# A change to a kernel

A Trainium2 kernel in raw Bass. Each change is traced through the code before it is run; then its result is given, and at the end why.

## The inputs

From the reference program:

~~~python
kernel_name = 'mk_sandwich_d1_jaxref_r8_3e604d'
~~~

The reference program's inputs, by name, type and shape:

~~~text
L0_attn_x: float32 [16, 512, 128]
L0_attn_Wr: float32 [128, 128]
L0_attn_Wk: float32 [128, 128]
L0_attn_Wv: float32 [128, 128]
L0_attn_Wo: float32 [128, 128]
L0_attn_r_mu: float32 [128]
L0_attn_k_mu: float32 [128]
L0_attn_v_mu: float32 [128]
L0_attn_w: float32 [128]
L0_attn_u: float32 [128]
L0_ffn_gate_W: float32 [8, 128]
L0_ffn_w1_e: float32 [8, 128, 512]
L0_ffn_w3_e: float32 [8, 128, 512]
L0_ffn_w2_e: float32 [8, 512, 128]
L0_ffn_w1_s: float32 [8, 128, 64]
L0_ffn_w3_s: float32 [8, 128, 64]
L0_ffn_w2_s: float32 [8, 64, 128]
~~~

## The kernel

This version passes the check below. Parts that the changes do not touch are left out, as marked.

~~~python
from contextlib import ExitStack
import concourse.bass as bass
from concourse import mybir
F32 = mybir.dt.float32
F32R = mybir.dt.float32r
BF16 = mybir.dt.bfloat16
I32 = mybir.dt.int32
ALU = mybir.AluOpType
ACT = mybir.ActivationFunctionType
AX_X = mybir.AxisListType.X
P = 128
EPS = 1e-5
LOWEST = -3.0e38
CONSTS = 21
def wait(eng, sem, value):
    if isinstance(value, int) and value <= 0:
        return
    eng.wait_ge(sem, value)
class Own:
    def __init__(self, eng, sem, per, step, passed=None):
        self.eng, self.sem, self.per, self.base, self.n, self.passed = eng, sem, per, step * per, 0, passed
    def did(self, ins):
        self.n += 1
        ins.then_inc(self.sem, 1)
    def settle(self):
        self.eng.wait_ge(self.sem, self.base + self.n)
        if self.passed is not None:
            self.eng.sem_inc(self.passed, 1)
    def end(self):
        assert self.n == self.per, (self.n, self.per)
def pipeline(eng, count, skew, step, turn=2, new_turn=lambda: None):
    first, last = skew + skew % 2 + 2, count - count % 2
    last -= (last - first) % turn
    for t in range(first):
        step(t, t % turn, t // turn)
    with eng.Fori(0, (last - first) // turn) as i:
        new_turn()
        for n in range(first, first + turn):
            step(turn * i + n, n % turn, i + n // turn)
    new_turn()
    for t in range(last, count + skew):
        step(t, t % turn, t // turn)
def within(t, count):
    return not isinstance(t, int) or 0 <= t < count
def wait_turns(eng, sems, amount, n, at):
    if isinstance(n, int):
        wait(eng, sems[at], amount * (n // len(sems)))
    else:
        eng.wait_ge(sems[at], amount // len(sems) * (n - at))
def build(nc, x_d, Wr_d, Wk_d, Wv_d, Wo_d, rmu_d, kmu_d, vmu_d, w_d, u_d,
          gate_d, w1_d, w3_d, w2_d, w1s_d, w3s_d, w2s_d, out_d):
    NB, T, D = x_d.shape
    E, _, F = w1_d.shape
    NS, _, FS = w1s_d.shape
    J = T // P
    C = F // P
    SEL = 2
    TOK = NB * T
    GROUPS = [(0, 1), (1, 4)] + [(b, b + 4) for b in range(4, NB, 4)]
    SPLITS = 2 * E + 2
# ... lines 61 to 64 left out
    XW = D + 2
# ... lines 66 to 72 left out
    with ExitStack() as ctx:
        def sb(name, shape, dt=F32):
            return ctx.enter_context(nc.sbuf_tensor(name, shape, dt))
        def sem(name):
            return ctx.enter_context(nc.semaphore(name))
        def sem2(name):
            return [sem(name + "_even"), sem(name + "_odd")]
        bank = [ctx.enter_context(nc.psum_tensor(f"bank{n}", [P, 512], F32)) for n in range(8)]
# ... lines 81 to 91 left out
        gateT = sb("gateT", [P, E])
# ... lines 93 to 99 left out
        ident = sb("ident", [P, P])
# ... lines 101 to 109 left out
        xT = sb("xT", [P, 2, T + 2])
# ... lines 111 to 120 left out
        an = sb("an", [P, J, D])
        xf = sb("xf", [P, 2, J, XW])
        xfT = sb("xfT", [P, 2, T])
# ... lines 124 to 127 left out
        st3 = sb("st3", [P, J, 6])
        mv3 = sb("mv3", [P, 2, J, 2])
        veps3, nmean3 = sb("veps3", [P, 2, J]), sb("nmean3", [P, 2, J])
        rstd3, nbias3 = sb("rstd3", [P, 2, J]), sb("nbias3", [P, 2, J])
# ... lines 132 to 134 left out
        rstd2, nbias2 = sb("rstd2", [P, J]), sb("nbias2", [P, J])
        lmax = sb("lmax", [P, J])
        ldiff = sb("ldiff", [P, J, E])
        expl = sb("expl", [P, 2, J * E])
# ... lines 139 to 176 left out
        sg = xT[:, 0, 0:F]
        h = ek
        hT = th
        ys = sb("ys", [P, 2, D])
        yrow = sb("yrow", [P, 4], I32)
        fxT = xfT
        fxTh, fxTl = w13h[:, 0, :, :], w13l[:, 0, :, :]
        fsg = ek
        fh = enk
        y2 = w2[:, 0:4, :, :].rearrange("p (q n) c d -> p q (n c d)", q=2).rearrange("p q (j n) -> p q j n", j=J)
        acc, acc2, fn = xn, ekcnt[:, :, :].rearrange("p q (j d) -> p q j d", d=D), xT[:, 0, 0:J * D].rearrange("p (j d) -> p j d", d=D)
        res = y
        consts, consts0 = sem("consts"), sem("consts0")
# ... lines 190 to 196 stand in the diff
        ln2_stats, ln2_rstd = sem("ln2_stats"), sem("ln2_rstd")
        xn_ready, xT_psum, xT_ready = sem("xn_ready"), sem("xT_psum"), sem("xT_ready")
        rk_psum, v_psum, exps_ready = sem("rk_psum"), sem("v_psum"), sem("exps_ready")
        ekcnt_ready, y_ready, attn_psum, an_ready = sem("ekcnt_ready"), sem("y_ready"), sem("attn_psum"), sem("an_ready")
        xf_ready, xfT_psum, xfT_ready = sem("xf_ready"), sem("xfT_psum"), sem("xfT_ready")
        logits_psum, ldiff_ready, expl_ready = sem("logits_psum"), sem("ldiff_ready"), sem("expl_ready")
        both_ready, rank_psum, idx_ready = sem("both_ready"), sem("rank_psum"), sem("idx_ready")
        pads_ready, table_ready = sem("pads_ready"), sem("table_ready")
        padded, padded_unused = sem("padded"), sem("padded_unused")
        xs_in, ys_out = [sem(f"xs_in{n}") for n in range(4)], sem2("ys_out")
        xsT_psum, xsTh_ready, xsT_ready = sem("xsT_psum"), sem("xsTh_ready"), sem("xsT_ready")
        g_psum, u_psum, silu_ready, h_ready = sem("g_psum"), sem("u_psum"), sem("silu_ready"), sem("h_ready")
        hT_psum, hT_ready, y_psum, ys_ready = sem("hT_psum"), sem("hT_ready"), sem("y_psum"), sem("ys_ready")
        yrow_ready = sem("yrow_ready")
        f_in, y2_in, out_done = sem2("f_in"), sem2("y2_in"), sem2("out_done")
        fxTh_ready, fxT_ready = sem("fxTh_ready"), sem("fxT_ready")
# ... lines 213 to 219 stand in the diff
        ps_xT, ps_xfT, ps_r, ps_k, ps_attn, ps_small = (bank[n] for n in (0, 1, 2, 3, 6, 7))
        ps_v = (bank[4], bank[5])
        ps_logits = ps_small[:, 0:J * E]
        ps_rank = ps_small[:, J * E:2 * J * E]
        ps_total = ps_small[:, 2 * J * E:2 * J * E + E]
        ps_xsT, ps_g, ps_u, ps_hT, ps_y = (bank[n] for n in (0, 1, 2, 3, 4))
        ps_fg, ps_fu, ps_sh = bank[0:2], bank[2:4], bank[4:6]
        def xcols(b):
            v = x_all[:, b, :] if isinstance(b, int) else x_all[:, bass.ds(b, 1), :].rearrange("p a n -> p (a n)")
            return v.rearrange("p (j d) -> p j d", d=D)
        def weight(n):
            half = E // 2
            raw_w = stage[:, n // half % 2, n % half, :]
            if n >= 2 * E:
# ... lines 234 to 242 stand in the diff
        def _(sp):
            for n, wd in enumerate((Wr_d, Wk_d, Wv_d, Wo_d)):
                sp.dma_start(raw[:, n, :], wd).then_inc(w_small, 16)
            sp.dma_start(xcols(0), x_t[0]).then_inc(x_in[0], 16)
            sp.dma_start(gate_raw[:, :], gate_d).then_inc(w_small, 16)
            for n, vd in enumerate((rmu_d, kmu_d, vmu_d)):
                sp.dma_start(mu[:, n:n + 1], vd.rearrange("(d a) -> d a", a=1)).then_inc(w_small, 16)
            sp.dma_start(wvec[:, :], w_d.rearrange("(d a) -> d a", a=1)).then_inc(w_small, 16)
            sp.dma_start(uvec[:, :], u_d.rearrange("(d a) -> d a", a=1)).then_inc(w_small, 16)
            def load_x(g):
                for b in range(*GROUPS[g]):
                    sp.dma_start(xcols(b), x_t[b]).then_inc(x_in[g], 16)
            def load_w13(n):
                wait(sp, lo_ready, E // 2 * (n - 1))
                if n == 4:
                    for k, wd in enumerate((w1s_d, w3s_d)):
                        sp.dma_start(stage[:, n % 2, k, :].rearrange("p (n f) -> p n f", f=FS), wd.rearrange("n d f -> d n f"))\
                          .then_inc(w13_in[n], 16)
                else:
# ... lines 262 to 281 stand in the diff
                sp.dma_start(xs_d[bass.ds(row, P), :], zrow[:, :]).then_inc(padded, 16)
            sp.wait_ge(table_ready, 1)
            for q in range(2):
                sp.wait_ge(scattered[q], NB // 2 * SEL * J * 16)
            sp.wait_ge(padded, E * 16)
            sp.wait_ge(padded_unused, 16)
            def load_slot(k, at, turn):
                if within(k, SLOTS):
                    wait(sp, xsT_psum, k - 3)
                    wait(sp, yrow_ready, k - 3)
                    row = sp.value_load(slot_row[0:1, k:k + 1] if isinstance(k, int) else slot_row[0:1, bass.ds(k, 1)],
                                        min_val=0, max_val=ROWS - P)
                    sp.dma_start(xs[:, at, :], xs_d[bass.ds(row, P), :]).then_inc(xs_in[at], 16)
            pipeline(sp, SLOTS, 4, load_slot, turn=4)
            for q in range(2):
                sp.wait_ge(xfT_out[q], NB // 2 * 16)
            def carry(n, par, half):
                if within(n, NB):
                    wait(sp, fxT_ready, n - 1)
                    sp.dma_start(fxT[:, par, :], xfT_d[n * P:(n + 1) * P, :] if isinstance(n, int)
                                 else xfT_d[bass.ds(n * P, P), :]).then_inc(f_in[par], 16)
                if isinstance(n, int) and n == 1:
                    for q in range(2):
                        sp.wait_ge(ys_out[q], SLOTS // 2 * 16)
                b = n - 1
                if within(b, NB):
                    wait(sp, shared_used, b - 1)
                    src = ys_t[b] if isinstance(b, int) else ys_t[bass.ds(b, 1)].rearrange("a p j d -> p (a j) d")
                    sp.dma_start(y2[:, 1 - par, :, :], src).then_inc(y2_in[1 - par], 16)
                o = n - 4
                if within(o, NB):
                    sp.wait_ge(res_ready, o + 1)
                    dst = out_t[o] if isinstance(o, int) else out_t[bass.ds(o, 1)].rearrange("a p j d -> p (a j) d")
                    sp.dma_start(dst, res[:, par, :].rearrange("p (j d) -> p j d", d=D)).then_inc(out_done[par], 16)
            pipeline(sp, NB, 4, carry)
            for q in range(2):
                sp.wait_ge(out_done[q], NB // 2 * 16)
        @block.gpsimd
        def _(pool):
            g = nc.gpsimd
            g.memset(ident[:, :], 0.0).then_inc(consts0, 1)
# ... lines 323 to 342 left out
            for q in range(2):
                numbers(xf[:, q, :, D], [[2 * P, J]], base=2 * T * (q - 2), per_partition=2)
            pool.wait_ge(consts0, 2)
            const(g.affine_select(out=ident[:, :], in_=ident[:, :], compare_op=ALU.not_equal, fill=1.0, base=0,
# ... lines 347 to 353 left out
            def rsqrt(me, stats_sem, count, ve, nm, rs, nb, done, width):
                pool.wait_ge(stats_sem, count)
                pool.sem_inc(pool_passed, 1)
                me.did(g.tensor_tensor(rs, ve, mhalf[:, 0:width], ALU.pow))
                me.settle()
                g.tensor_tensor(nb, nm, rs, ALU.mult).then_inc(done, 1)
                me.end()
            def rsqrt1(g):
                tiles = slice(GROUPS[g][0] * J, GROUPS[g][1] * J)
                rsqrt(Own(pool, own["pool1"], 1, g, pool_passed), ln1_stats, g + 1,
                      veps1[:, tiles], nmean1[:, tiles], rstd1[:, tiles], nbias1[:, tiles], ln1_rstd,
# ... lines 365 to 399 stand in the diff
                pool.indirect_dma_start(ys_d[:, :], bass.IndirectOffsetOnAxis(ap=yrow[:, at:at + 1], axis=0),
                                        ys[:, at % 2, :], None, bounds_check=SEL * TOK - 1, oob_is_err=False)\
                    .then_inc(ys_out[at % 2], 16)
            pipeline(pool, SLOTS, 0, spread, turn=4)
            def last_norm(b, par, half):
                if within(b, NB):
                    rsqrt(Own(pool, own["poolf"], 1, b, pool_passed), fstats, b + 1,
                          veps2[:, :], nmean2[:, :], rstd2[:, :], nbias2[:, :], frstd, J)
            pipeline(pool, NB, 0, last_norm)
        @block.scalar
        def _(act):
            s = nc.scalar
            act.wait_ge(w_small, 160)
            s.activation(eu[:, :], uvec[:, :], ACT.Exp).then_inc(setup_act, 1)
            act.wait_ge(setup_dve, 2)
            s.activation(decay[:, :], wfull[:, :], ACT.Exp, scale=-1.0).then_inc(setup_act, 1)
            s.activation(grow[:, :], wfull[:, :], ACT.Exp).then_inc(setup_act, 1)
            act.wait_ge(consts, CONSTS)
            def tiles_of(small, b):
                return small[:, b * J:(b + 1) * J] if isinstance(b, int) else small[:, bass.ds(b * J, J)]
            def norm(dst, src, rs, nb):
                for j in range(J):
# ... lines 422 to 438 stand in the diff
                    wait(act, ekcnt_ready, m - 1)
                    s.activation(th[:, par, :], ps_r[:, :], ACT.Tanh, scale=0.5)
                    s.activation(enk[:, par, :], ps_k[:, :], ACT.Exp, scale=-1.0)
# ... lines 442 to 469 stand in the diff
                if within(k - 4, SLOTS):
                    act.wait_ge(yrow_ready, k - 3)
                    wait_turns(act, ys_out, 16, k - 4, par)
                    act.wait_ge(y_psum, k - 3)
                    s.activation(ys[:, par, :], ps_y[:, 0:D], ACT.Copy).then_inc(ys_ready, 1)
                if within(k - 3, SLOTS):
                    wait(act, y_psum, k - 4)
                    act.wait_ge(hT_psum, k - 2)
                    s.activation(hT[:, 1 - par, :], ps_hT[:, :], ACT.Copy).then_inc(hT_ready, 1)
                if within(k - 1, SLOTS):
                    wait(act, h_ready, k - 1)
                    act.wait_ge(g_psum, k)
                    s.activation(sg, ps_g[:, :], ACT.Silu).then_inc(silu_ready, 1)
                if within(k, SLOTS):
                    wait(act, u_psum, k - 1)
                    act.wait_ge(xsT_psum, k + 1)
                    s.activation(xsTh[:, par, :], ps_xsT[:, 0:P], ACT.Copy).then_inc(xsTh_ready, 1)
            pipeline(act, SLOTS, 4, tile)
            act.wait_ge(h_ready, SLOTS)
            act.wait_ge(hT_psum, SLOTS)
            def shared(t, par, half):
                m, r = t - 1, t - 3
                def silu(c):
                    if within(m, NB):
                        act.wait_ge(fgu_psum, C * m + (c + 1))
                        wait(act, fh_ready, C * m + (c - 1))
                        s.activation(fsg[:, c % 2, :], ps_fg[c % 2][:, :], ACT.Silu).then_inc(fsilu, 1)
                def part(js):
                    if within(r, NB):
                        for j in js:
                            last = s.activation(fn[:, j, :], acc2[:, 1 - par, j, :], ACT.Identity,
                                                bias=nbias2[:, j:j + 1], scale=rstd2[:, j:j + 1])
                        return last
                silu(0)
                if within(r, NB):
                    act.wait_ge(frstd, r + 1)
                    wait(act, res_ready, r)
                part(range(0, J // 2))
                silu(1)
                last = part(range(J // 2, J))
                if within(r, NB):
                    last.then_inc(fn_ready, 1)
                silu(2)
                if within(t, NB):
                    act.wait_ge(f_in[par], 16 * half + 16)
                    wait(act, fgu_psum, C * (t - 1))
                    s.activation(fxTh[:, par, :], fxT[:, par, :], ACT.Copy).then_inc(fxTh_ready, 1)
                silu(3)
            pipeline(act, NB, 3, shared)
        @block.tensor
        def _(pe):
            p = nc.tensor
            pe.wait_ge(w_small, 160)
            pe.wait_ge(consts, CONSTS)
            for n in range(4):
                p.transpose(bank[0][:, n * P:(n + 1) * P], raw[:, n, :], ident[:, :])
# ... lines 526 to 532 stand in the diff
                if within(m, NB):
                    pe.wait_ge(xT_ready, m + 1)
                    wait(pe, exps_ready, m)
                    project(0, ps_r)
                    project(1, ps_k).then_inc(rk_psum, 1)
                if within(c, NB):
# ... lines 539 to 545 stand in the diff
                    wait(pe, an_ready, b)
                    for j in range(J):
                        last = p.matmul(ps_attn[:, j * P:(j + 1) * P], y[:, 1 - par, j * P:(j + 1) * P], woT[:, :],
                                        start=True, stop=True)
                    last.then_inc(attn_psum, 1)
                if within(c, NB):
# ... lines 552 to 558 stand in the diff
                    wait(pe, y_ready, m - 1)
                    project(2, ps_v[par]).then_inc(v_psum, 1)
                if within(a, NB):
                    pe.wait_ge(xn_ready, a + 1)
                    wait(pe, xT_ready, a)
                    for j in range(J):
                        last = p.transpose(ps_xT[:, j * P:(j + 1) * P], xn[:, j, :], ident[:, :])
                    last.then_inc(xT_psum, 1)
                if within(c, NB):
                    pe.wait_ge(both_ready, c + 1)
                    p.matmul(ps_rank, upper[:, :], both[:, :], start=True, stop=False)
                    for j in range(1, J):
                        p.matmul(ps_rank[:, j * E:J * E], ones[:, :], both[:, 0:(J - j) * E], start=False, stop=(j == J - 1))
# ... lines 572 to 578 stand in the diff
                p.matmul(dst, lh, rl, start=False, stop=False)
                return p.matmul(dst, lh, rh, start=False, stop=True)
            pe.wait_ge(w_big, 32)
            pe.wait_ge(lo_ready, 2 * E)
            pe.wait_ge(table_ready, 1)
            def expert(k):
                return pe.value_load(slot_ei[0:1, k:k + 1] if isinstance(k, int) else slot_ei[0:1, bass.ds(k, 1)],
                                     min_val=0, max_val=E - 1)
            known = []
            def tile(k, at, turn):
# ... lines 589 to 593 left out
                if within(k - 3, SLOTS):
                    wait(pe, h_ready, k - 2)
                    for c in range(C):
                        last = p.transpose(ps_hT[:, c * P:(c + 1) * P], h[:, q, c * P:(c + 1) * P], ident[:, :])
                    last.then_inc(hT_psum, 1)
                if within(k - 1, SLOTS):
                    if isinstance(k, int) and k == 1:
# ... lines 601 to 604 left out
                if within(k, SLOTS):
                    pe.wait_ge(xs_in[at], 16 * turn + 16)
                    p.transpose(ps_xsT[:, 0:P], xs[:, at, 0:D], ident[:, :]).then_inc(xsT_psum, 1)
                if within(k - 1, SLOTS):
                    up(ps_u, 1).then_inc(u_psum, 1)
                if within(k - 3, SLOTS):
                    e3 = known[-3] if len(known) >= 3 else expert(k - 3)
                    pe.wait_ge(hT_ready, k - 2)
                    for c in range(C):
                        last = p.matmul(ps_y[:, 0:D], hT[:, q, c * P:(c + 1) * P],
                                        w2[:, bass.ds(e3, 1), c, :].rearrange("p a d -> p (a d)"),
                                        start=(c == 0), stop=(c == C - 1))
                    last.then_inc(y_psum, 1)
# ... lines 618 to 620 left out
            def shared(m, par, half):
                def up(c):
                    wait(pe, fh_ready, C * m + (c - 1))
                    x = (fxTh[:, par, :], fxTl[:, par, :])
                    for n, dst in enumerate((ps_fg, ps_fu)):
                        last = split(dst[c % 2][:, :], (sh_h[:, n, c * P:(c + 1) * P], sh_l[:, n, c * P:(c + 1) * P]), x)
                    last.then_inc(fgu_psum, 1)
                def down(b, q, c):
                    pe.wait_ge(fh_ready, C * b + (c + 1))
                    if c == 0:
                        wait(pe, shared_used, b - 1)
                    for j in range(J):
                        last = p.matmul(ps_sh[q][:, j * P:(j + 1) * P], fh[:, c % 2, j * P:(j + 1) * P], w2s[:, c, :],
                                        start=(c == 0 and j == 0), stop=(c == C - 1), skip_group_check=True)
                    last.then_inc(down_done, 1)
# ... lines 636 to 646 left out
        def _(dve):
            v = nc.vector
            stats1 = Own(dve, own["stats1"], NB * J + len(GROUPS), 0)
            def first_stats(g):
                start, stop = GROUPS[g]
                dve.wait_ge(x_in[g], 16 * (stop - start))
                dve.sem_inc(dve_passed, 1)
                for b in range(start, stop):
                    for j in range(J):
                        stats1.did(v.bn_stats(st1[:, (b - start) * J + j, :], xcols(b)[:, j, :]))
                stats1.settle()
                dve.sem_inc(dve_passed, 1)
                for n in range((stop - start) * J):
                    last = v.bn_aggr(mv1[:, start * J + n, :], st1[:, n, :])
                stats1.did(last)
                stats1.settle()
                tiles = slice(start * J, stop * J)
                v.tensor_scalar(veps1[:, tiles], mv1[:, tiles, 1], EPS, None, ALU.add)
                v.tensor_scalar(nmean1[:, tiles], mv1[:, tiles, 0], -1.0, None, ALU.mult).then_inc(ln1_stats, 1)
# ... lines 666 to 670 left out
            v.tensor_scalar(wfull[:, :], wfull[:, :], wvec[:, 0:1], None, ALU.add).then_inc(setup_dve, 1)
            v.tensor_scalar(omu[:, :], mu[:, :], -1.0, 1.0, ALU.mult, ALU.add).then_inc(setup_dve, 1)
            dve.wait_ge(setup_dve, 3)
            dve.wait_ge(turned, 1)
            for n in range(3):
                src = bank[0][:, n * P:(n + 1) * P]
                v.tensor_scalar(mix_w[:, n, 0, :], src, mu[:, n:n + 1], None, ALU.mult).then_inc(setup_dve, 1)
                v.tensor_scalar(mix_w[:, n, 1, :], src, omu[:, n:n + 1], None, ALU.mult).then_inc(setup_dve, 1)
            v.tensor_scalar(woT[:, :], bank[0][:, 3 * P:4 * P], 0.5, None, ALU.mult).then_inc(setup_dve, 1)
            v.tensor_copy(gateT[:, :], bank[1][:, 0:E]).then_inc(setup_dve, 1)
            dve.wait_ge(setup_act, 3)
# ... lines 682 to 695 stand in the diff
                logits = ps_logits.rearrange("p (j e) -> p j e", e=E)
                best = xf[:, cp, :, D + 1]
                def low(n):
                    hi, lo, raw_w = weight(n)
                    dve.wait_ge(hi_ready, n + 1)
                    v.tensor_tensor(lo, raw_w, hi.bitcast(F32), ALU.subtract).then_inc(lo_ready, 1)
                def m_ekv():
                    dve.wait_ge(v_psum, m + 1)
                    mix_next.did(v.tensor_tensor(ekv[:, :], ps_v[par][:, :], ek[:, par, :], ALU.mult))
                def m_bprev():
                    dve.wait_ge(exps_ready, m + 1)
                    mix_next.did(v.tensor_tensor_scan(Bprev[:, 2:T], grow[:, 1:T - 1], enk[:, par, 1:T - 1], 0.0,
                                                      ALU.mult, ALU.add))
                def m_vb():
                    mix.settle()
                    mix.did(v.tensor_tensor(vb[:, :], ekv[:, :], Bprev[:, :], ALU.mult))
                def m_aprev():
                    mix.did(v.tensor_tensor_scan(Aprev[:, 2:T], decay[:, 1:T - 1], ekv[:, 1:T - 1], 0.0,
                                                 ALU.mult, ALU.add))
                def m_cnt():
                    mix.settle()
                    dve.wait_ge(ekcnt_ready, b + 1)
                    mix.did(v.tensor_tensor(vb[:, :], vb[:, :], ekcnt[:, bp, :], ALU.add))
                def m_wkv():
                    mix.settle()
                    mix.did(v.scalar_tensor_tensor(out=vb[:, :], in0=vb[:, :], scalar=eu[:, 0:1], in1=Aprev[:, :],
                                                   op0=ALU.mult, op1=ALU.add))
                def m_y():
                    mix.settle()
                    mix.end()
                    wait(dve, attn_psum, b - 1)
                    v.scalar_tensor_tensor(out=y[:, bp, :], in0=th[:, bp, :], scalar=1.0, in1=vb[:, :],
                                           op0=ALU.add, op1=ALU.mult).then_inc(y_ready, 1)
                def l_stats(j):
                    if j == 0:
                        dve.wait_ge(attn_psum, b + 1)
                        dve.sem_inc(dve_passed, 1)
                    ln2.did(v.bn_stats(st2[:, j, :], ps_attn[:, j * P:(j + 1) * P]))
                def l_aggr():
                    ln2.settle()
                    dve.sem_inc(dve_passed, 1)
                    for j in range(J):
                        last = v.bn_aggr(mv2[:, j, :], st2[:, j, :])
                    ln2.did(last)
                def l_done():
                    ln2.settle()
                    ln2.end()
                    wait(dve, an_ready, b)
                    v.tensor_scalar(veps2[:, :], mv2[:, :, 1], EPS, None, ALU.add)
                    v.tensor_scalar(nmean2[:, :], mv2[:, :, 0], -1.0, None, ALU.mult).then_inc(ln2_stats, 1)
                def r_max():
                    dve.wait_ge(logits_psum, c + 1)
                    route.did(v.tensor_reduce(lmax[:, :], logits, AX_X, ALU.max))
                def r_diff():
                    route.settle()
                    wait(dve, expl_ready, c)
                    v.tensor_tensor(ldiff[:, :, :], logits, over(lmax[:, :]), ALU.subtract).then_inc(ldiff_ready, 1)
# ... lines 753 to 756 left out
                def r_best():
                    route.settle()
                    wait_turns(dve, scattered, SEL * J * 16, c, cp)
# ... lines 760 to 767 left out
                def r_rmax():
                    route.settle()
                    route.did(v.tensor_reduce(rmax[:, :], rest[:, :, :], AX_X, ALU.max))
                def r_cand2():
                    route.settle()
                    route.did(v.tensor_tensor(cand2[:, :, :], rest[:, :, :], over(rmax[:, :]), ALU.is_equal))
                def r_cand3():
                    route.settle()
                    route.did(v.tensor_tensor(cand3[:, :, :], cand2[:, :, :], first[:, :, :], ALU.mult))
                def r_best2():
                    route.settle()
                    route.did(v.tensor_reduce(cbest2[:, :], cand3[:, :, :], AX_X, ALU.max))
                def r_two():
                    route.settle()
                    route.did(v.tensor_tensor(two, cand3[:, :, :], over(cbest2[:, :]), ALU.is_equal))
                def r_both():
                    route.settle()
                    route.end()
                    v.tensor_tensor(both[:, :], chosen[:, 0, :], chosen[:, 1, :], ALU.add).then_inc(both_ready, 1)
                def twice(x):
                    return x.rearrange("p (a n) -> p a n", a=1).to_broadcast([P, SEL, J * E])
                def p_gates():
# ... lines 790 to 792 left out
                    place.did(v.tensor_reduce(zsum[:, :], expl[:, cp, :].rearrange("p (j e) -> p j e", e=E), AX_X, ALU.add))
                    place.did(v.tensor_scalar(xf[:, cp, :, D], xf[:, cp, :, D], float(2 * 2 * T), None, ALU.add))
                def p_sums():
                    place.settle()
                    place.did(v.tensor_reduce(gsum[:, :, :].rearrange("p k j -> p (k j)"), pickedg[:, :, :], AX_X, ALU.add))
                    place.did(v.reciprocal(zinv[:, :], zsum[:, :]))
                def p_rank():
                    dve.wait_ge(rank_psum, c + 1)
                    place.did(v.tensor_tensor(rank[:, :, :], ps_rank.rearrange("p (j e) -> p j e", e=E),
                                              nextrow[:, :].rearrange("p (a e) -> p a e", a=1).to_broadcast([P, J, E]),
                                              ALU.add))
                def p_gates2():
                    place.settle()
                    place.did(v.tensor_tensor(nextrow[:, :], ps_total, nextrow[:, :], ALU.add))
                    eight = slice(c * 8, c * 8 + 8) if isinstance(c, int) else bass.ds(c * 8, 8)
                    place.did(v.scalar_tensor_tensor(
                        out=gates_all[:, eight].rearrange("p (k j) -> p k j", k=SEL), in0=gsum[:, :, :], scalar=0.5,
                        in1=zinv[:, :].rearrange("p (a j) -> p a j", a=1).to_broadcast([P, SEL, J]),
                        op0=ALU.mult, op1=ALU.mult))
                def p_pick():
                    place.did(v.tensor_tensor(picked[:, :, :].rearrange("p (k j) e -> p k (j e)", k=SEL), chosen[:, :, :],
                                              twice(rank[:, :, :].rearrange("p j e -> p (j e)")), ALU.mult))
                def p_rows():
                    place.settle()
                    place.did(v.tensor_reduce(posf[:, :], picked[:, :, :], AX_X, ALU.add))
                    place.settle()
# ... lines 819 to 870 stand in the diff
                dc.settle()
            dve.wait_ge(own["place"], NB * 10)
            v.tensor_copy(nextrow_i[:, :], nextrow[:, :]).then_inc(pads_ready, 1)
            dve.wait_ge(w_big, 32)
            dc.did(v.tensor_scalar(w2s[:, :, :], w2s[:, :, :], 0.5 / NS, None, ALU.mult))
            do(v.tensor_tensor(tcount[:, :], nextrow[:, :], region0[:, :], ALU.subtract))
            do(v.tensor_tensor(tedge[:, :, :],
                               tcount[:, :].rearrange("p (e a) -> p e a", a=1).to_broadcast([P, E, TOK // P]),
                               edge0[:, :].rearrange("p (a n) -> p a n", a=1).to_broadcast([P, E, TOK // P]), ALU.is_gt))
            do(v.tensor_reduce(tnum[:, :], tedge[:, :, :], AX_X, ALU.add))
            dc.did(v.tensor_tensor_scan(tend[:, :], one8[:, :], tnum[:, :], 0.0, ALU.mult, ALU.add))
            do(v.tensor_scalar(tjump[:, :], tnum[:, :], -float(P), float(REGION), ALU.mult, ALU.add))
# ... lines 883 to 885 left out
            dc.did(v.tensor_reduce(slot_n[:, :], past[:, :, :].rearrange("p e n -> p n e"), AX_X, ALU.add))
            do(v.tensor_tensor(pastj[:, :, :], past[:, :, :],
                               tjump[:, :].rearrange("p (e a) -> p e a", a=1).to_broadcast([P, E, SLOTS]), ALU.mult))
            dc.did(v.tensor_reduce(slot_r[:, :], pastj[:, :, :].rearrange("p e n -> p n e"), AX_X, ALU.add))
            do(v.tensor_scalar(slot_e[:, :], slot_n[:, :], float(E - 1), None, ALU.min))
            do(v.tensor_scalar(slot_ne[:, :], slot_e[:, :], -1.0, float(E), ALU.mult, ALU.add))
            dc.end()
            v.tensor_copy(slot_ei[:, :], slot_e[:, :])
            v.scalar_tensor_tensor(out=slot_row[:, :], in0=slotno[:, :], scalar=float(P), in1=slot_r[:, :],
                                   op0=ALU.mult, op1=ALU.add).then_inc(table_ready, 1)
            def tile(k, at, turn):
# ... lines 897 to 901 left out
                if within(k - 1, SLOTS):
                    wait(dve, hT_psum, k - 2)
                    dve.wait_ge(silu_ready, k)
                    dve.wait_ge(u_psum, k)
                    v.tensor_tensor(h[:, 1 - par, :], ps_u[:, :], sg, ALU.mult).then_inc(h_ready, 1)
                if within(k, SLOTS):
# ... lines 908 to 911 left out
                    v.scalar_tensor_tensor(out=yrow[:, at:at + 1], in0=xs[:, at, D + 1:D + 2], scalar=ne,
                                           in1=xs[:, at, D:D + 1], op0=ALU.not_equal, op1=ALU.add).then_inc(yrow_ready, 1)
            pipeline(dve, SLOTS, 4, tile, turn=4)
            dve.wait_ge(ys_ready, SLOTS)
            def combine(t, par, half):
                m, b, r = t - 1, t - 2, t - 3
                acc_own = Own(dve, own["acc"], 3 * J + 1, b)
                has_b = within(b, NB)
# ... lines 920 to 922 left out
                def hidden(c):
                    if within(m, NB):
                        dve.wait_ge(fsilu, C * m + (c + 1))
                        wait(dve, down_done, C * m + (c - 1))
# ... lines 927 to 929 left out
                if has_b:
                    dve.wait_ge(down_done, C * (b + 1))
                    dve.wait_ge(y2_in[par], 8 * (b - par) + 16 if not isinstance(b, int) else 16 * (b // 2) + 16)
# ... lines 933 to 936 left out
                if has_b:
                    acc_own.settle()
                    wait(dve, fn_ready, b - 1)
# ... lines 940 to 943 left out
                if has_b:
                    acc_own.settle()
                    dve.sem_inc(dve_passed, 1)
# ... lines 947 to 958 left out
                if has_b:
                    acc_own.settle()
                    dve.sem_inc(dve_passed, 1)
                    for j in range(J):
                        last = v.bn_aggr(mv2[:, j, :], st2[:, j, :])
# ... lines 964 to 966 left out
                    wait(dve, fn_ready, b)
                    v.tensor_scalar(veps2[:, :], mv2[:, :, 1], EPS, None, ALU.add).then_inc(shared_used, 1)
                    v.tensor_scalar(nmean2[:, :], mv2[:, :, 0], -1.0, None, ALU.mult).then_inc(fstats, 1)
# ... lines 970 to 991 left out
~~~

## The check

Each version is built for the chip and then run in the instruction-level simulator with its race detector on. The run must end, and the outputs must be finite and agree with the reference within bounds. A version can fail by a data race, a semaphore race, a deadlock, NaN or inf, wrong values, a read of memory that it has not written, or a refusal by the build. The simulator fills memory that was never written with NaN and refuses most reads of bytes that still belong to an earlier tile. The race detector takes semaphore waits and drains, with what follows from them, as order. Queue order serves between TensorE's matmuls and transposes, except in the row-tile case below; on another engine it does not order a compute instruction's write after an earlier compute instruction's read, whatever the distance. It also counts as data races, when nothing orders them, two engines on one PSUM bank and 32-partition quadrant, reads included; two matmuls from different row tiles of one tiling mode into one bank and quadrant; and two Pool instructions in which different Q7 cores both read or both write the same 16 partitions, the cores being counted from each operand's start partition. A wait on an engine's compute instruction covers its earlier compute instructions. Most reads of SBUF or PSUM bytes last written under another tensor's name are refused, padding included.

## Change 1, to the kernel above

~~~diff
--- before.py
+++ after.py
@@ -190,7 +190,7 @@
         w_small, w_big = sem("w_small"), sem("w_big")
         turned, setup_act, setup_dve = sem("turned"), sem("setup_act"), sem("setup_dve")
         x_in, w13_in = [sem(f"x_in{n}") for n in range(len(GROUPS))], [sem(f"w13_in{n}") for n in range(5)]
-        xfT_out, scattered = sem2("xfT_out"), sem2("scattered")
+        xfT_out, scattered, residual_done = sem2("xfT_out"), sem2("scattered"), sem("residual_done")
         hi_ready, lo_ready = sem("hi_ready"), sem("lo_ready")
         ln1_stats, ln1_rstd = sem("ln1_stats"), sem("ln1_rstd")
         ln3_stats, ln3_rstd = sem("ln3_stats"), sem("ln3_rstd")
@@ -213,7 +213,7 @@
         fgu_psum, fsilu, fh_ready = sem("fgu_psum"), sem("fsilu"), sem("fh_ready")
         down_done, shared_used = sem("down_done"), sem("shared_used")
         fstats, frstd, fn_ready, res_ready = sem("fstats"), sem("frstd"), sem("fn_ready"), sem("res_ready")
-        own = {k: sem("own_" + k) for k in ("stats1", "ln3", "mix", "ln2", "res", "route", "place", "table", "pool1", "pool3", "pool2",
+        own = {k: sem("own_" + k) for k in ("stats1", "ln3", "mix", "ln2", "route", "place", "table", "pool1", "pool3", "pool2",
                                             "acc", "fln", "poolf")}
         act_passed, pool_passed, dve_passed = sem("act_passed"), sem("pool_passed"), sem("dve_passed")
         block = ctx.enter_context(nc.Block())
@@ -234,9 +234,9 @@
                 return sh_h[:, n - 2 * E, :], sh_l[:, n - 2 * E, :], raw_w
             return w13h[:, n % E, n // E, :], w13l[:, n % E, n // E, :], raw_w
         def first_groups(t):
-            return {0: [1], 1: [2], 3: [3], 4: [4]}.get(t, []) if isinstance(t, int) else []
+            return {0: [1], 1: [2, 3], 2: [4]}.get(t, []) if isinstance(t, int) else []
         def splits(t):
-            return {1: range(0, SPLITS // 2), 2: range(SPLITS // 2, SPLITS)}.get(t, ()) if isinstance(t, int) else ()
+            return {1: range(0, E), 2: range(E, 2 * E), 3: range(2 * E, SPLITS)}.get(t, ()) if isinstance(t, int) else ()
         def group_of(b):
             return sum(b >= end for _, end in GROUPS)
         @block.sync
@@ -262,20 +262,20 @@
                     some = slice(n % 2 * (E // 2), (n % 2 + 1) * (E // 2))
                     sp.dma_start(stage[:, n % 2, :, :], (w3_d if n // 2 else w1_d)[some].rearrange("e d f -> d e f"))\
                       .then_inc(w13_in[n], 16)
-            for load, n in ((load_x, 1), (load_w13, 0), (load_w13, 1), (load_x, 2), (load_x, 3), (load_x, 4),
-                            (load_w13, 2), (load_w13, 3), (load_w13, 4)):
+            for load, n in ((load_x, 1), (load_w13, 0), (load_w13, 1), (load_x, 2), (load_x, 3),
+                            (load_w13, 2), (load_x, 4), (load_w13, 3), (load_w13, 4)):
                 load(n)
             sp.wait_ge(lo_ready, SPLITS)
             sp.dma_start(w2[:, :, :, :], w2_d.rearrange("e (c f) d -> f e c d", f=P)).then_inc(w_big, 16)
             sp.dma_start(w2s[:, :, :], w2s_d.rearrange("n f d -> (n f) d").rearrange("(c f) d -> f c d", f=P))\
               .then_inc(w_big, 16)
             def mix(t, par, half):
-                c = t - 4
+                c = t - 5
                 if within(c, NB):
                     sp.wait_ge(xfT_ready, c + 1)
                     sp.dma_start(xfT_d[c * P:(c + 1) * P, :] if isinstance(c, int) else xfT_d[bass.ds(c * P, P), :],
-                                 xfT[:, par, :]).then_inc(xfT_out[par], 16)
-            pipeline(sp, NB, 4, mix)
+                                 xfT[:, 1 - par, :]).then_inc(xfT_out[1 - par], 16)
+            pipeline(sp, NB, 5, mix)
             sp.wait_ge(pads_ready, 1)
             for e in range(E):
                 row = sp.value_load(nextrow_i[0:1, e:e + 1], min_val=0, max_val=E * REGION - P)
@@ -365,35 +365,33 @@
                       tiles.stop - tiles.start)
             rsqrt1(0)
             def step(t, par, half):
-                m, b, c, d = t - 2, t - 3, t - 4, t - 5
-                q = 1 - par
-                def scatter(k, js, q):
-                    for j in js:
+                m, b, r, c, d = t - 2, t - 3, t - 4, t - 5, t - 6
+                def scatter(k, q):
+                    for j in range(J):
                         pool.indirect_dma_start(
                             xs_d[:, :], bass.IndirectOffsetOnAxis(ap=idx[:, q, k * J + j:k * J + j + 1], axis=0),
                             xf[:, q, j, :], None).then_inc(scattered[q], 16)
+                if within(d, NB):
+                    scatter(1, par)
+                if within(r, NB):
+                    rsqrt(Own(pool, own["pool3"], 1, r, pool_passed), ln3_stats, r + 1,
+                          veps3[:, par, :], nmean3[:, par, :], rstd3[:, par, :], nbias3[:, par, :], ln3_rstd, J)
                 if within(b, NB):
                     rsqrt(Own(pool, own["pool2"], 1, b, pool_passed), ln2_stats, b + 1,
                           veps2[:, :], nmean2[:, :], rstd2[:, :], nbias2[:, :], ln2_rstd, J)
+                for group in first_groups(t):
+                    rsqrt1(group)
                 if within(m, NB):
                     pool.wait_ge(exps_ready, m + 1)
                     pool.sem_inc(pool_passed, 1)
                     wait(pool, y_ready, m - 1)
                     pool.sem_inc(pool_passed, 1)
                     g.tensor_tensor(ekcnt[:, par, :], ek[:, par, :], cnt[:, :], ALU.mult).then_inc(ekcnt_ready, 1)
-                if within(d, NB):
-                    scatter(1, range(1, J), 1 - par)
-                if within(b, NB):
-                    rsqrt(Own(pool, own["pool3"], 1, b, pool_passed), ln3_stats, b + 1,
-                          veps3[:, q, :], nmean3[:, q, :], rstd3[:, q, :], nbias3[:, q, :], ln3_rstd, J)
-                for group in first_groups(t):
-                    rsqrt1(group)
                 if within(c, NB):
                     pool.wait_ge(idx_ready, c + 1)
                     pool.sem_inc(pool_passed, 1)
-                    scatter(0, range(J), par)
-                    scatter(1, range(1), par)
-            pipeline(pool, NB, 5, step)
+                    scatter(0, 1 - par)
+            pipeline(pool, NB, 6, step)
             def spread(k, at, turn):
                 pool.wait_ge(ys_ready, k + 1)
                 pool.sem_inc(pool_passed, 1)
@@ -422,17 +420,13 @@
                     last = s.activation(dst(j), src[:, j, :], ACT.Identity, bias=nb[:, j:j + 1], scale=rs[:, j:j + 1])
                 return last
             def step(t, par, half):
-                a, m, b, c = t - 1, t - 2, t - 3, t - 4
+                a, m, b, r, c = t - 1, t - 2, t - 3, t - 4, t - 5
+                q = 1 - par
                 if within(c, NB):
-                    act.wait_ge(ln3_rstd, c + 1)
-                    wait_turns(act, scattered, SEL * J * 16, c, par)
-                    act.sem_inc(act_passed, 1)
-                    norm(lambda j: xf[:, par, j, 0:D], xcols(c), rstd3[:, par, :], nbias3[:, par, :])\
-                        .then_inc(xf_ready, 1)
+                    wait(act, logits_psum, c - 1)
+                    wait_turns(act, xfT_out, 16, c, q)
                     act.wait_ge(xfT_psum, c + 1)
-                    wait(act, logits_psum, c - 1)
-                    wait_turns(act, xfT_out, 16, c, par)
-                    s.activation(xfT[:, par, :], ps_xfT[:, :], ACT.Copy).then_inc(xfT_ready, 1)
+                    s.activation(xfT[:, q, :], ps_xfT[:, :], ACT.Copy).then_inc(xfT_ready, 1)
                 if within(m, NB):
                     act.wait_ge(rk_psum, m + 1)
                     wait(act, y_ready, m - 1)
@@ -442,28 +436,34 @@
                     s.activation(ek[:, par, :], ps_k[:, :], ACT.Exp).then_inc(exps_ready, 1)
                 if within(c, NB):
                     act.wait_ge(ldiff_ready, c + 1)
-                    s.activation(expl[:, par, :], ldiff[:, :, :].rearrange("p j e -> p (j e)"), ACT.Exp)\
+                    s.activation(expl[:, q, :], ldiff[:, :, :].rearrange("p j e -> p (j e)"), ACT.Exp)\
                      .then_inc(expl_ready, 1)
                 if within(a, NB):
                     act.wait_ge(ln1_rstd, group_of(a) + 1 if isinstance(a, int) else len(GROUPS))
                     wait(act, xT_psum, a)
                     act.sem_inc(act_passed, 1)
                     norm(lambda j: xn[:, j, :], xcols(a), tiles_of(rstd1, a), tiles_of(nbias1, a)).then_inc(xn_ready, 1)
-                if within(b, NB):
-                    act.wait_ge(ln2_rstd, b + 1)
-                    norm(lambda j: an[:, j, :], ps_attn[:, :].rearrange("p (j d) -> p j d", d=D), rstd2, nbias2)\
-                        .then_inc(an_ready, 1)
-                if within(a, NB):
                     wait(act, v_psum, a - 1)
                     act.wait_ge(xT_psum, a + 1)
-                    s.activation(xT[:, 1 - par, 2:T + 2], ps_xT[:, :], ACT.Copy).then_inc(xT_ready, 1)
+                    s.activation(xT[:, q, 2:T + 2], ps_xT[:, :], ACT.Copy).then_inc(xT_ready, 1)
                 for n in splits(t):
                     if n % (E // 2) == 0:
                         act.wait_ge(w13_in[n // (E // 2)], 32 if n == 2 * E else 16)
                         act.sem_inc(act_passed, 1)
                     hi, _, raw_w = weight(n)
                     s.activation(hi, raw_w, ACT.Copy).then_inc(hi_ready, 1)
-            pipeline(act, NB, 4, step)
+                if within(r, NB):
+                    wait_turns(act, scattered, SEL * J * 16, r, par)
+                    act.wait_ge(ln3_rstd, r + 1)
+                    act.sem_inc(act_passed, 1)
+                    norm(lambda j: xf[:, par, j, 0:D], xcols(r), rstd3[:, par, :], nbias3[:, par, :])\
+                        .then_inc(xf_ready, 1)
+                if within(b, NB):
+                    wait(act, residual_done, b)
+                    act.wait_ge(ln2_rstd, b + 1)
+                    norm(lambda j: an[:, j, :], ps_attn[:, :].rearrange("p (j d) -> p j d", d=D), rstd2, nbias2)\
+                        .then_inc(an_ready, 1)
+            pipeline(act, NB, 5, step)
             act.wait_ge(y_ready, NB)
             act.wait_ge(v_psum, NB)
             def tile(k, par, half):
@@ -526,7 +526,7 @@
             p.transpose(bank[1][:, 0:E], gate_raw[:, :], ident[0:E, 0:E]).then_inc(turned, 1)
             pe.wait_ge(setup_dve, 11)
             def step(t, par, half):
-                a, m, b, c = t - 1, t - 2, t - 3, t - 4
+                a, m, b, c = t - 1, t - 2, t - 3, t - 5
                 def project(n, dst):
                     p.matmul(dst[:, :], mix_w[:, n, 0, :], xT[:, par, 2:T + 2], start=True, stop=False)
                     return p.matmul(dst[:, :], mix_w[:, n, 1, :], xT[:, par, 1:T + 1], start=False, stop=True)
@@ -539,7 +539,7 @@
                     pe.wait_ge(xf_ready, c + 1)
                     wait(pe, xfT_ready, c)
                     for j in range(J):
-                        last = p.transpose(ps_xfT[:, j * P:(j + 1) * P], xf[:, par, j, 0:D], ident[:, :])
+                        last = p.transpose(ps_xfT[:, j * P:(j + 1) * P], xf[:, 1 - par, j, 0:D], ident[:, :])
                     last.then_inc(xfT_psum, 1)
                 if within(b, NB):
                     pe.wait_ge(y_ready, b + 1)
@@ -552,7 +552,7 @@
                     pe.wait_ge(xfT_ready, c + 1)
                     wait(pe, idx_ready, c)
                     for j in range(J):
-                        last = p.matmul(ps_logits[:, j * E:(j + 1) * E], xfT[:, par, j * P:(j + 1) * P], gateT[:, :],
+                        last = p.matmul(ps_logits[:, j * E:(j + 1) * E], xfT[:, 1 - par, j * P:(j + 1) * P], gateT[:, :],
                                         start=True, stop=True)
                     last.then_inc(logits_psum, 1)
                 if within(m, NB):
@@ -572,7 +572,7 @@
                     for j in range(J):
                         last = p.matmul(ps_total, ones[:, :], both[:, j * E:(j + 1) * E], start=(j == 0), stop=(j == J - 1))
                     last.then_inc(rank_psum, 1)
-            pipeline(pe, NB, 4, step)
+            pipeline(pe, NB, 5, step)
             def split(dst, left, right, last_stop=True):
                 (lh, ll), (rh, rl) = left, right
                 p.matmul(dst, ll, rh, start=True, stop=False)
@@ -682,14 +682,15 @@
             def over(small):
                 return small.rearrange("p (j a) -> p j a", a=1).to_broadcast([P, J, E])
             def step(t, par, half):
-                m, b, c, bp, cp = t - 2, t - 3, t - 4, 1 - par, par
-                has_m, has_b, has_c = within(m, NB), within(b, NB), within(c, NB)
-                ln3 = Own(dve, own["ln3"], J + 1, b)
+                m, b, r, c = t - 2, t - 3, t - 4, t - 5
+                bp, rp, cp = 1 - par, par, 1 - par
+                has_m, has_b, has_r, has_c = (within(n, NB) for n in (m, b, r, c))
+                ln3 = Own(dve, own["ln3"], J + 1, r)
                 mix = Own(dve, own["mix"], 6, b)
                 mix.n = 2
                 mix_next = Own(dve, own["mix"], 6, m)
                 ln2 = Own(dve, own["ln2"], J + 1, b)
-                rsd = Own(dve, own["res"], 1, b)
+                rsd = Own(dve, residual_done, 1, r)
                 route = Own(dve, own["route"], 10, c)
                 place = Own(dve, own["place"], 10, c)
                 one, two = (chosen[:, k, :].rearrange("p (j e) -> p j e", e=E) for k in range(SEL))
@@ -819,52 +820,49 @@
                     place.end()
                     v.tensor_copy(idx[:, cp, :], posf[:, :]).then_inc(idx_ready, 1)
                 def residual():
-                    dve.wait_ge(an_ready, b + 1)
-                    rsd.did(v.tensor_tensor(xcols(b), an[:, :, :], xcols(b), ALU.add))
-                def stats_of_b(j):
-                    if j == 0:
-                        rsd.settle()
-                        rsd.end()
-                        dve.sem_inc(dve_passed, 1)
-                    ln3.did(v.bn_stats(st3[:, j, :], xcols(b)[:, j, :]))
+                    dve.wait_ge(an_ready, r + 1)
+                    rsd.did(v.tensor_tensor(xcols(r), an[:, :, :], xcols(r), ALU.add))
+                    rsd.settle()
+                    rsd.end()
+                def third_stats():
+                    dve.sem_inc(dve_passed, 1)
+                    for j in range(J):
+                        ln3.did(v.bn_stats(st3[:, j, :], xcols(r)[:, j, :]))
+                def third_aggr():
+                    ln3.settle()
+                    dve.sem_inc(dve_passed, 1)
+                    wait(dve, xf_ready, r - 1)
+                    dve.sem_inc(dve_passed, 1)
+                    for j in range(J):
+                        last = v.bn_aggr(mv3[:, rp, j, :], st3[:, j, :])
+                    ln3.did(last)
+                    ln3.settle()
+                    ln3.end()
+                    v.tensor_scalar(veps3[:, rp, :], mv3[:, rp, :, 1], EPS, None, ALU.add)
+                    v.tensor_scalar(nmean3[:, rp, :], mv3[:, rp, :, 0], -1.0, None, ALU.mult).then_inc(ln3_stats, 1)
                 def run(has, *parts):
                     if has:
                         for part in parts:
                             part() if callable(part) else part[0](*part[1:])
                 run(has_b, m_vb, m_aprev, m_cnt, m_wkv, m_y)
+                run(has_r, residual, third_stats, third_aggr)
                 for n in splits(t):
                     low(n)
                 for j in range(J):
                     run(has_b, (l_stats, j))
+                run(has_c, r_max)
                 run(has_b, l_aggr)
-                run(has_c, r_max, r_diff)
+                run(has_c, r_diff)
                 run(has_b, l_done)
                 run(has_c, r_cand)
                 run(has_m, m_bprev)
                 run(has_c, r_best, r_one, r_rest)
                 run(has_m, m_ekv)
-                run(has_c, r_rmax, r_cand2, r_cand3, r_best2, r_two)
-                run(has_b, residual)
-                run(has_c, r_both, p_gates)
-                run(has_b, (stats_of_b, 0), (stats_of_b, 1))
-                run(has_c, p_sums)
-                run(has_b, (stats_of_b, 2), (stats_of_b, 3))
-                if has_b:
-                    ln3.settle()
-                    dve.sem_inc(dve_passed, 1)
-                    wait(dve, xf_ready, b - 1)
-                    dve.sem_inc(dve_passed, 1)
-                    for j in range(J):
-                        last = v.bn_aggr(mv3[:, bp, j, :], st3[:, j, :])
-                    ln3.did(last)
-                    ln3.settle()
-                    ln3.end()
-                    v.tensor_scalar(veps3[:, bp, :], mv3[:, bp, :, 1], EPS, None, ALU.add)
-                    v.tensor_scalar(nmean3[:, bp, :], mv3[:, bp, :, 0], -1.0, None, ALU.mult).then_inc(ln3_stats, 1)
+                run(has_c, r_rmax, r_cand2, r_cand3, r_best2, r_two, r_both, p_gates, p_sums, p_rank, p_gates2, p_pick,
+                    p_rows)
                 for g in first_groups(t):
                     first_stats(g)
-                run(has_c, p_rank, p_gates2, p_pick, p_rows)
-            pipeline(dve, NB, 4, step)
+            pipeline(dve, NB, 5, step)
             dc = Own(dve, own["table"], 12, 0)
             def do(ins):
                 dc.did(ins)
~~~

### Trace

**1. Inventory, in diff order.**
- Semaphores: `residual_done` is added and `own["res"]` dropped.
- `first_groups` becomes {0:[1], 1:[2,3], 2:[4]}. `splits` covers t=1,2,3 in runs E, E, 2. The SP load order puts `load_x(4)` after `load_w13(2)`.
- SP `mix`: c=t-5, `xfT[:, 1-par]`, `xfT_out[1-par]`, skew 5.
- Pool: r=t-4, c=t-5, d=t-6, skew 6. The second-choice scatters all move to d. The ln3 rsqrt uses r and `par`.
- ACT: xfT, expl (parity `q`) and logits use c=t-5; the xf norm uses r=t-4; the `an` norm moves last behind `residual_done`.
- PE: c=t-5, reading `xf` and `xfT` at `1-par`.
- DVE: residual and third LN use r, early in the step; `r_max` moves before `l_aggr`; route and place run together.

**2. Pipeline bounds.** GROUPS ends with (12,16), since five groups match `load_x` 4, so NB=16. With skew 5, `first = 5+1+2 = 8` and `last = 16`. Static t is 0..7, the loop runs 8..15 in four trips, and the tail is 16..20. In the loop c is 3..10 and r is 4..11, all in range. With skew 6, `first = 8` and the tail is 16..21, so d reaches 15 at t=21. `isinstance` treats loop indices as always present, and that holds here.

**3. Parities.** r=t-4 has parity par: ACT `xf[:, par]`, `rstd3[:, par]`, DVE `rp = par` and Pool `veps3[:, par]` agree. c=t-5 has parity 1-par: SP, PE, `cp = 1 - par`, `expl[:, q]` and `scatter(0, 1 - par)` agree. d=t-6 has par, as `scatter(1, par)` uses. `wait_turns(..., r, par)` in the loop gives 64*(r-par), a multiple of 128, equal to the static 128*(r//2).

**4. Start-up: can the loads lock?** SP issues x1, w0, w1, x2, x3, then w2 behind lo_ready E/2, then x4, then w3 behind E, and w4 behind 3E/2. DVE at t=1 runs `low(0..E-1)` before `first_stats(2)` and `(3)`. These lows need ACT splits at t=1, whose inputs are w0 and w1, issued without a wait. ACT reaches them after xn(0), needing `ln1_rstd` 1 from `rsqrt1(0)`.
At t=2 the lows E..2E-1 need w2 and w3, behind lo_ready E/2 and E, both reached at t=1. `first_stats(4)` follows, and x4 stands before w3 on SP. At t=3 w4 needs 3E/2, reached at t=2. Stage slot 0 is refilled by w4 only after chunk 2's lows, so no overwrite occurs.

**5. Early LN1 consumers.** Pool t=0 takes group 1, t=1 takes 2 and 3, t=2 takes 4 before `ekcnt`. ACT at a=1 (t=2) wants 2, and a=4 (t=5) wants 3. The loop's a≥7 wants 5, given at t=2. Pool t=2 waits for the end of DVE t=2; does DVE t=2 need Pool's `ekcnt` of that step? No: `m_cnt` waits for it at t=3. `st1` is shared by consecutive groups 2 and 3, and `stats1.settle()` after bn_aggr closes the overwrite.

**6. Residual chain, t=4.** DVE runs `m_y` for b=1, then residual r=0 with `dve.wait_ge(an_ready, 1)`, from the end of ACT t=3. `Own(dve, residual_done, 1, 0)` settles at 1. ACT at t=4 writes `an` for b=1 after `wait(act, residual_done, 1)`, so tile 0's read has completed. The middle trip t=10 has r=6: residual waits 7, settles 7; ACT b=7 waits 7. Last, t=19: r=15 waits an_ready 16, given at t=18. `l_done` keeps `wait(dve, an_ready, b)`, which covers Pool's read of `veps2`.

**7. Third LN buffers.** `third_aggr` writes `mv3[:, rp]` and then veps3/nmean3 over tile r-2. `wait(dve, xf_ready, r - 1)` means tiles 0..r-2 are normalised, hence Pool and ACT have finished with those slots. At t=6, r=2, it wants 1, given by ACT t=4. `st3` is rewritten after the previous step's `ln3.settle()` on its bn_aggr. The stats read x after `rsd.settle()`, giving the same-engine read after write that the Trainium skill's VectorE page demands.

**8. xf reuse and scatter.** At t=6 ACT wants tile 2 in xf[0]: scattered[0] ≥ 128. Tile 0 gives four scatters at Pool t=5 and four at Pool t=6, 8*16=128. The latter open the Pool step, before `ln3_stats` is awaited, so ACT is not in a cycle. PE's read of tile 0 is covered by `xfT_psum` 1, awaited by ACT at t=5. Can tile 2's own scatters meet the wait early? They need its idx, which needs its xf; impossible.
DVE overwrites `idx[:, cp]` and xf's D columns for c after `r_best` waits for c-2's full 128; the last four of those scatters were issued by Pool at step c+4, before DVE's step c+5.

**9. xfT and logits.** ACT copies c after `logits_psum ≥ c-1` (reader c-2 done) and `xfT_out` of c-2. PE rewrites bank 1 after `xfT_ready ≥ c`. PE writes bank 7 logits after `idx_ready ≥ c`, past DVE's total read. The rank matmuls wait for `both_ready`; between it and `rank_psum` DVE runs p_gates and p_sums, whose printed operands are in SBUF. Bank 6: DVE stats precede ln2_rstd, ACT follows it, and PE rewrites after an_ready.

**10. Cycle test in one full step.** DVE m_y needs Pool t-1; residual needs ACT t-1. PE: r/k, transpose c (xf from ACT t-1), attn after m_y, logits after ACT's first copy. ACT: copy, exps, then expl awaiting ldiff. DVE gets attn and logits from PE without needing ACT beyond that copy, so ldiff arrives. Then xn(a), PE's a transpose, `both_ready`, rank, `p_rank`. ACT's late xf and `an` norms need Pool t, fed by third_aggr and l_done early in DVE's step. Pool's idx wait is last. No edge returns.

**11. Removed interleaving on DVE.** Did stats settles hide hazards? `p_sums` and `p_gates2` each begin with `place.settle()`, so gsum, zinv, rank and nextrow are complete and read before rewriting. `p_rows` settles before and after posf. lmax's overwrite in `r_max` follows many settles after the previous `r_diff`; `r_diff` itself settles route. `mix_next` still adds bprev and ekv, matching `mix.n = 2`. The bodies of r_cand, r_best and the start of p_gates are left out, but their relative order is unchanged.

**12. Tail and later phase.** SP's wait of NB//2*128 per parity still matches all scatters. `table_ready` follows every DVE step, so PE's and SP's bank and xfT reuse stays ordered. sg over xT keeps `v_psum ≥ NB`. `own["res"]` has no printed user left.

**13. Weighing.** No fault was found. The riskiest new access is ACT's `an` overwrite while the residual runs a step later; `wait(act, residual_done, b)` closes it. Next is xf reuse across split scatters, closed by the full 128 count. The remaining doubt is in left-out lines. The forecast is a pass.

Verdict before the run: it passes the check (chance of passing: 88 in 100).

### Result

The version passed the check.

## Why change 1 passed

A near version deadlocked:

~~~text
DeadlockException: Deadlock detected!
simulate(): machine quiescent with 11 timeline(s) still parked — deadlock:
  Core 0: DVE waits for ACT, ACT waits for PL, PL waits for DVE.
  The program has branches, so an instruction said to be still to come may never run.
  Core 0: DVE is stuck at I-4007 (TensorTensor, kernel.py:702): hi_ready (Sem122) is 16 and must be >= 17. ACT I-1254 (Activation, kernel.py:465) would add 1, but comes 5 instructions after I-1248, where ACT is stuck; 1 more instruction would add to it.
[cut]
~~~

From that version to this one:

~~~diff
--- before.py
+++ after.py
@@ -447,4 +447,10 @@
                     act.wait_ge(xT_psum, a + 1)
                     s.activation(xT[:, q, 2:T + 2], ps_xT[:, :], ACT.Copy).then_inc(xT_ready, 1)
+                for n in splits(t):
+                    if n % (E // 2) == 0:
+                        act.wait_ge(w13_in[n // (E // 2)], 32 if n == 2 * E else 16)
+                        act.sem_inc(act_passed, 1)
+                    hi, _, raw_w = weight(n)
+                    s.activation(hi, raw_w, ACT.Copy).then_inc(hi_ready, 1)
                 if within(r, NB):
                     wait_turns(act, scattered, SEL * J * 16, r, par)
@@ -458,10 +464,4 @@
                     norm(lambda j: an[:, j, :], ps_attn[:, :].rearrange("p (j d) -> p j d", d=D), rstd2, nbias2)\
                         .then_inc(an_ready, 1)
-                for n in splits(t):
-                    if n % (E // 2) == 0:
-                        act.wait_ge(w13_in[n // (E // 2)], 32 if n == 2 * E else 16)
-                        act.sem_inc(act_passed, 1)
-                    hi, _, raw_w = weight(n)
-                    s.activation(hi, raw_w, ACT.Copy).then_inc(hi_ready, 1)
             pipeline(act, NB, 5, step)
             act.wait_ge(y_ready, NB)
~~~

The easiest break is the start-up order on ACT, where static steps 1 to 3 mix weight splits with layer-norm work. At t=3 `splits` gives n from 2E, and DVE calls `low(n)` before `l_done`, the source of `ln2_stats` for b=0. Pool's `rsqrt` turns that into `ln2_rstd`, which ACT awaits before the `an` norm. So ACT must issue its splits ahead of `act.wait_ge(ln2_rstd, b + 1)`. The passing version puts `for n in splits(t):` directly after the `xT` copy, before both late norms.

The near version had that loop last. The message shows the cycle: DVE at I-4007 needs `hi_ready` 17 and has 16. The add is ACT's I-1254, behind I-1248. With E=8, 16 equals 2E, so the splits of t=1 and t=2 had finished and n=16 at t=3 was missing. ACT's park is likely the `ln2_rstd` wait for b=0, since r is -1 there; the message names only "ACT waits for PL, PL waits for DVE". Steps 1 and 2 escape because b is still negative. The deciding rule comes from the code and the message: each engine issues in program order, so a wait blocks every increment written after it.

On a chip. No chip run of this version is shown, and a pass in the simulator leaves that open.

The trace in hindsight. The forecast was right. Steps 4 and 10 come nearest. Step 4 checks that the t=3 splits have their stage data, but never asks what stands ahead of them on ACT. Step 10 walks ACT as copy, exps, expl, `xn`, then the late norms; it leaves out `splits` and `low`, so "No edge returns" is not shown for t=3, where `l_done` does follow a wait on ACT's splits. The pass settles that order for the simulator, and also the doubts of step 11 about the left-out bodies of `r_cand`, `r_best` and `p_gates`. The trace took NB as 16 from the group indices."}

To carry over. When one-off start-up work is moved within a pipelined step, walk each static trip separately: list the waits ahead of each increment on its engine, and check that none depends on work the consumer issues after waiting for that increment.
